# Q/K operand stacking for the split-precision attention scores: DRAM scratch layout, store and reload DMAs, and their semaphore counts

A Trainium2 kernel in raw Bass, reviewed for correctness before it was run.

## The reference

~~~python
import numpy as np
import jax
import jax.numpy as jnp
def _softmax(x, axis=-1):
    return jax.nn.softmax(x, axis=axis)
def _gelu(x):
    return jax.nn.gelu(x, approximate=True)
def _silu(x):
    return jax.nn.silu(x)
def _sigmoid(x):
    return jax.nn.sigmoid(x)
def _layernorm(x, axis=-1, eps=1e-05):
    m = jnp.mean(x, axis=axis, keepdims=True)
    v = jnp.var(x, axis=axis, keepdims=True)
    return (x - m) / jnp.sqrt(v + eps)
def _scatter_add(tgt, idx, src, axis=0):
    return tgt.at[idx].add(src)
def _segment_sum(src, seg, n):
    return jax.ops.segment_sum(src, seg, n)
kernel_name = 'mk_pixart_resid_d1_seqx_r4_b0005e'
def setup_inputs(seed: int=0):
    np.random.seed(seed)
    _w = jnp.asarray
    def _rec_inputs():
        import jax
        import jax.numpy as jnp
        _rk = jax.random.key(seed)
        x = -0.0002928 + 1 * jax.random.normal(jax.random.fold_in(_rk, 1), (16, 128, 512), jnp.float32)
        _lenS = 128 - jax.random.randint(jax.random.fold_in(_rk, 7), (16,), 0, max(1, 128 // 4) + 1, jnp.int32)
        _lenS2 = 128 - jax.random.randint(jax.random.fold_in(_rk, 8), (16,), 0, max(1, 128 // 4) + 1, jnp.int32)
        _ctx_2048P = jax.random.normal(jax.random.fold_in(_rk, 11), (16, 16, 512), jnp.float32)
        _ctx_2048c = jax.random.dirichlet(jax.random.fold_in(_rk, 511), 0.3 * jnp.ones((16,), jnp.float32), (16, 128))
        _ctx_2048t = jnp.einsum('bsk,bkd->bsd', _ctx_2048c, _ctx_2048P)
        _ctx_2048t = _ctx_2048t * jax.lax.rsqrt(jnp.mean(jnp.square(_ctx_2048t)) + 1e-12) * 0.953939
        ctx_2048 = -1.39393e-06 + 0.999914 * (_ctx_2048t + 0.3 * jax.random.normal(jax.random.fold_in(_rk, 611), (16, 128, 512), jnp.float32))
        itok_B_779_1933 = jax.random.randint(jax.random.fold_in(_rk, 12), (16,), 779, 1934, jnp.int32)
        return (x, ctx_2048, itok_B_779_1933)
    x, ctx_2048, itok_B_779_1933 = _rec_inputs()
    def _L0_xcond_setup():
        import jax, jax.numpy as jnp
        import numpy as np
        NUM_HEADS = 8
        HEAD_DIM = 64
        AVG_K_LENGTH = 20
        SCALE = 1.0 / (HEAD_DIM ** 0.5 * float(np.log(AVG_K_LENGTH)))
        key = jax.random.key(seed)
        k1, k2, k3, k4 = jax.random.split(key, 4)
        B, HD, LQ, LK = (4, NUM_HEADS * HEAD_DIM, 512, 512)
        q = jax.random.normal(k1, (B, HD, LQ), dtype=jnp.float32)
        k = jax.random.normal(k2, (B, HD, LK), dtype=jnp.float32)
        v = jax.random.normal(k3, (B, HD, LK), dtype=jnp.float32)
        k_length = jax.random.randint(k4, (B,), 128, LK + 1, dtype=jnp.int32)
        return {'q': q, 'k': k, 'v': v, 'k_length': k_length}
    _L0_xcond_all = _L0_xcond_setup()
    _L0_xcond_in = {k: v for k, v in _L0_xcond_all.items() if k in ()}
    del _L0_xcond_all
    def _L0_ffn_setup():
        import jax, jax.numpy as jnp
        import numpy as np
        NUM_ACT = 2
        key = jax.random.key(seed)
        k1, k2, k3, k4, k5 = jax.random.split(key, 5)
        B, S, D, I, E = (4, 128, 512, 1024, 8)
        x = jax.random.normal(k1, (B, S, D), dtype=jnp.float32)
        gate_w = jax.random.normal(k2, (E, D), dtype=jnp.float32) * 0.02
        w1 = jax.random.normal(k3, (E, I, D), dtype=jnp.float32) * 0.02
        w2 = jax.random.normal(k4, (E, D, I), dtype=jnp.float32) * 0.02
        w3 = jax.random.normal(k5, (E, I, D), dtype=jnp.float32) * 0.02
        return {'x': x, 'gate_w': gate_w, 'w1': w1, 'w2': w2, 'w3': w3}
    _L0_ffn_all = _L0_ffn_setup()
    _L0_ffn_in = {k: v for k, v in _L0_ffn_all.items() if k in ('gate_w', 'w1', 'w2', 'w3')}
    del _L0_ffn_all
    return {'x': x, 'ctx_2048': ctx_2048, 'itok_B_779_1933': itok_B_779_1933, 'L0_ffn_gate_w': _L0_ffn_in['gate_w'], 'L0_ffn_w1': _L0_ffn_in['w1'], 'L0_ffn_w2': _L0_ffn_in['w2'], 'L0_ffn_w3': _L0_ffn_in['w3']}
def reference(x, ctx_2048, itok_B_779_1933, L0_ffn_gate_w, L0_ffn_w1, L0_ffn_w2, L0_ffn_w3):
    import jax
    import jax.numpy as jnp
    def _L0_xcond_ref(q, k, v, k_length):
        import jax, jax.numpy as jnp
        import numpy as np
        NUM_HEADS = 8
        HEAD_DIM = 64
        AVG_K_LENGTH = 20
        SCALE = 1.0 / (HEAD_DIM ** 0.5 * float(np.log(AVG_K_LENGTH)))
        b, hd, lq = q.shape
        lk = k.shape[-1]
        d = hd // NUM_HEADS
        qh = q.reshape(b, NUM_HEADS, d, lq)
        kh = k.reshape(b, NUM_HEADS, d, lk)
        vh = v.reshape(b, NUM_HEADS, d, lk)
        s = SCALE * jnp.log(k_length.astype(jnp.float32))[:, None, None, None]
        attn = jnp.einsum('bhdq,bhdk->bhqk', qh, kh)
        attn = jax.nn.softmax(s * attn, axis=-1)
        out = jnp.einsum('bhqk,bhdk->bhdq', attn, vh)
        return out.reshape(b, hd, lq)
    def _L0_ffn_ref(x, gate_w, w1, w2, w3):
        import jax, jax.numpy as jnp
        import numpy as np
        NUM_ACT = 2
        B, S, D = x.shape
        xt = x.reshape(-1, D)
        scores = jnp.einsum('ti,ei->te', xt, gate_w)
        probs = jax.nn.softmax(scores, axis=-1)
        expert_weights, expert_indices = jax.lax.top_k(probs, NUM_ACT)
        expert_weights = expert_weights / expert_weights.sum(axis=-1, keepdims=True)
        x1 = jax.nn.silu(jnp.einsum('ti,eoi->teo', xt, w1))
        x3 = jnp.einsum('ti,eoi->teo', xt, w3)
        expert_outs_all = jnp.einsum('teo,eio->tei', x1 * x3, w2)
        sel = jnp.take_along_axis(expert_outs_all, expert_indices[:, :, None], axis=1)
        out = jnp.einsum('tai,ta->ti', sel, expert_weights)
        return out.reshape(B, S, D)
    x = x + _L0_xcond_ref(_layernorm(x, axis=-1), ctx_2048, ctx_2048, itok_B_779_1933)
    x = x + _L0_ffn_ref(_layernorm(x, axis=-1), L0_ffn_gate_w, L0_ffn_w1, L0_ffn_w2, L0_ffn_w3)
    return x
_drawn_inputs = setup_inputs
def setup_inputs(seed=0):
    import zlib
    import numpy as np
    out = dict(_drawn_inputs(seed))
    spreads = {}
    factors = {}
    for name, (base, spread) in spreads.items():
        noise = np.random.default_rng([zlib.crc32(name.encode()), seed]).standard_normal(out[name].shape)
        drawn = base * np.exp(spread * noise) if base else spread * noise
        out[name] = jnp.asarray(drawn.astype(out[name].dtype))
    for name, factor in factors.items():
        out[name] = (out[name] * factor).astype(out[name].dtype)
    return out
~~~

## The kernel before

This version passed the check below.

Parts that the change does not touch are left out, as marked.

~~~python
from contextlib import ExitStack
import numpy as np
import concourse.bass as bass
from concourse import mybir
ALU = mybir.AluOpType
ACT = mybir.ActivationFunctionType
F32 = mybir.dt.float32
BF16 = mybir.dt.bfloat16
I32 = mybir.dt.int32
U32 = mybir.dt.uint32
AX_X = mybir.AxisListType.X
P = 128
LOOP_FIRST, LOOP_LAST = 2, 6
LEAD = 5
ENGINE_STEPS = {"prep": 14, "z": 4, "route_a": 6, "route_b": 5}
class Batch:
    def __init__(self, pair, parity, low, high):
        self.pair, self.parity = pair, parity
        self.low, self.high = low, high
    @property
    def n(self):
        return self.pair * 2 + self.parity
    def plus(self, k):
        p = self.parity + k
        return Batch(self.pair + p // 2, p % 2, self.low + k, self.high + k)
    def within(self, first, last):
        inside = first <= self.low and self.high <= last
        assert inside or self.high < first or self.low > last
        return inside
class Steps:
    def __init__(self, wait, sem, index, each):
        self.wait, self.sem, self.index, self.each, self.done = wait, sem, index, each, 0
    def step(self, instruction):
        self.done += 1
        instruction.then_inc(self.sem, 1)
        self.wait(self.sem, self.index * self.each + self.done)
    def end(self):
        assert self.done == self.each, (self.done, self.each)
def build(nc, x, ctx_kv, lengths, wpack, gate_t, out):
    B, HD, L = x.shape
    LK = ctx_kv.shape[2]
    H = 8
    DH = HD // H
    E, _, WLEN = wpack.shape
    D = L
    I = WLEN // (3 * D // P)
    KD, KI = D // P, I // P
    assert WLEN == KD * I * 2 + KI * D and HD == P and L == LK == 512
    SCALE = 1.0 / (64 ** 0.5 * float(np.log(20)))
    EPS = 1e-5
    TOK = B * P
    REG = TOK + P
    T = (2 * TOK + E * (P - 1)) // P
    CH = 1024
    NCH = WLEN // CH
    KROWS, MROW = 6 * DH, 6 * DH
    pd = nc.dram_tensor("parts_dram", [B, P, 6, L], BF16, kind="Internal").ap()
    zs = nc.dram_tensor("slots_dram", [E * REG, D], F32, kind="Internal").ap()
    ys = nc.dram_tensor("expert_out_dram", [T * P, D], F32, kind="Internal").ap()
    sums_dram = nc.dram_tensor("sums_dram", [B, H, L], F32, kind="Internal").ap()
    recips_dram = nc.dram_tensor("recips_dram", [B, H, L], F32, kind="Internal").ap()
    maxima_dram = nc.dram_tensor("maxima_dram", [B, 2, H * L], BF16, kind="Internal").ap()
    with ExitStack() as cx:
        def sb(name, shape, dt):
            return cx.enter_context(nc.sbuf_tensor(name, shape, dt))
        def pb(name, shape, dt=F32):
            return cx.enter_context(nc.psum_tensor(name, shape, dt))
        def sem(name):
            return cx.enter_context(nc.semaphore(name))
        xres = sb("xres", [P, B, L], F32)
        W = sb("W", [P, 2 * 2 * WLEN], BF16)
        stage = sb("stage", [P, 2, CH], F32)
        ident = sb("ident", [P, P], F32)
        numbers = sb("numbers", [P, E], F32)
        first_rows = sb("first_rows", [P, E], F32)
        scores2 = sb("scores2", [P, B, 2], F32)
        experts2 = sb("experts2", [P, B, 2], F32)
        rows = sb("rows", [P, B, 2], F32)
        half = 2 * WLEN
        probs = W[:, half:half + 16384].bitcast(F32).rearrange("p (b j k q) -> p b j k q", b=2, j=4, k=2)
        ks = W[:, half + 16384:half + 24576].rearrange("p (b h k) -> p b h k", b=2, h=H)
        U = sb("U", [P, 11264], F32)
        qs = U[:, 0:4096].bitcast(BF16).rearrange("p (b h q) -> p b h q", b=2, h=H)
        parts = U[:, 4096:7168].bitcast(BF16).rearrange("p (b c q) -> p b c q", b=2, c=6)
        vt = U[:, 7168:9216].rearrange("p (b k h c) -> p b k h c", b=2, k=4, h=H)
        cin = U[:, 9216:10240].rearrange("p (b k) -> p b k", b=2)
# ... lines 87 to 150 left out
        hTp = [sc[0], sc[1]]
        names = """setup numbered consts rows_set gate_in len_in ln_ready sb_ready chain table_chain prep_steps z_steps
            route_a_steps route_b_steps pd_out sums_out rec_out m_out den_in rec_in m_in cv_in p1_ready p1_used scores_ready
            exp_done pv_done og_ready vt_ps vt_ready u_ready us_ready r_ready t_ready x1_ready x1_kept zt_ps zt_ready
            gate_ready gate_used mask_ready rank_ready rank_used idx_ready rec_ready st1_steps
            st2_steps st1_ready st2_ready prep_done z_ready mt_ready m_steps m_ready chunk_steps w_ready
            tab_ready zero_out tiles_done xt_ps xt_hi xt_lo up_ready silu_done h_ready ht_ps ht_hi ht_lo
            yb_ready pool_held dve_held sp_held gexp_ready gate_w_ready comb_steps comb_done out_done attn_done routed cnt_ready zero_ready""".split()
        S = {n: sem(n) for n in names}
        loads = [sem(f"loads{i}") for i in range(2)]
        st_in = [[sem(f"stack{i}{j}") for j in range(2)] for i in range(2)]
        slots_out = [sem(f"slots_out{i}") for i in range(2)]
        w_in = [sem(f"w_in{i}") for i in range(2)]
        xrow_in = [sem(f"xrow_in{i}") for i in range(2)]
        y_out = [sem(f"y_out{i}") for i in range(2)]
        g_in = [sem(f"g_in{i}") for i in range(4)]
        def slots(engine, body):
            for b in range(-3, 2 * LOOP_FIRST):
                body(Batch(b // 2, b % 2, b, b))
            with engine.Fori(LOOP_FIRST, LOOP_LAST) as i:
                for par in range(2):
                    body(Batch(i, par, 2 * LOOP_FIRST + par, 2 * LOOP_LAST - 2 + par))
            for b in range(2 * LOOP_LAST, B + 2):
                body(Batch(b // 2, b % 2, b, b))
        N_CONST = 10
        block = cx.enter_context(nc.Block())
        @block.sync
        def _(sp):
            sp.dma_start(len_i[:, :], lengths.partition_broadcast(P)).then_inc(S["len_in"], 16)
            sp.dma_start(gw[:, :, :], gate_t.rearrange("(k p) e -> p k e", p=P)).then_inc(S["gate_in"], 16)
            sp.wait_ge(S["consts"], N_CONST)
            def reload(b, half_h):
                heads = slice(4 * half_h, 4 * half_h + 4)
                src = pd[bass.ds(b.n, 1)].rearrange("o p c q -> (o p) c q") \
                    .rearrange("(h d) c q -> c d h q", h=H)
                row = 0
                for n in (3, 2, 1):
                    for c in range(n):
                        r = row + DH * c
                        sp.dma_start(qs[r:r + DH, b.parity, heads, :], src[c, :, heads, :]) \
                            .then_inc(st_in[b.parity][half_h], 16)
                        sp.dma_start(ks[r:r + DH, b.parity, heads, :], src[3 + 3 - n, :, heads, :]) \
                            .then_inc(st_in[b.parity][half_h], 16)
                    row += DH * n
            def slot(b):
                nb = b.plus(1)
                if nb.within(0, B - 1):
                    if b.within(1, B):
                        sp.wait_ge(S["scores_ready"], b.n * 32)
                    reload(nb, 1)
                lb = b.plus(3)
                if lb.within(0, B - 1):
                    if b.within(-1, B):
                        sp.wait_ge(S["prep_done"], b.n + 2)
                    sp.dma_start(xres[:, bass.ds(lb.n, 1), :], x[bass.ds(lb.n, 1)].rearrange("o p q -> p o q")) \
                        .then_inc(loads[lb.parity], 16)
                    sp.dma_start(cin[:, lb.parity, :], ctx_kv[bass.ds(lb.n, 1)].rearrange("o p q -> p (o q)")) \
                        .then_inc(loads[lb.parity], 16)
                pv, pbt = b.plus(-1), b.plus(2)
                behind, ahead2 = pv.within(0, B - 1), pbt.within(0, B - 1)
                if behind:
                    sp.wait_ge(S["og_ready"], b.n * 2)
                    for g in range(2):
                        sp.dma_start(sums_dram[bass.ds(pv.n, 1), 4 * g:4 * g + 4].rearrange("o h q -> (o h) q"),
                                     og[16:113:32, g, :]).then_inc(S["sums_out"], 16)
                    sp.wait_ge(S["sums_out"], b.n * 32)
                    sp.dma_start(den[:, :], sums_dram[bass.ds(pv.n, 1)].rearrange("o h (p f) -> (o h p) f", f=32)) \
                        .then_inc(S["den_in"], 16)
                if ahead2:
                    sp.wait_ge(S["prep_done"], b.n + 3)
                    sp.dma_start(pd[bass.ds(pbt.n, 1)].rearrange("o p c q -> p (o c) q"),
                                 parts[:, pbt.parity]).then_inc(S["pd_out"], 16)
                if behind:
                    sp.wait_ge(S["rec_ready"], b.n)
                    sp.dma_start(recips_dram[bass.ds(pv.n, 1)].rearrange("o h (p f) -> (o h p) f", f=32),
                                 rden[:, :]).then_inc(S["rec_out"], 16)
                    sp.wait_ge(S["rec_out"], b.n * 16)
                    sp.nop().then_inc(S["sp_held"], 1)
                    if b.within(2, B):
                        sp.wait_ge(S["r_ready"], b.n - 1)
                    sp.dma_start(r8[:, :], recips_dram[bass.ds(pv.n, 1)].rearrange("o h q -> (o h) q")) \
                        .then_inc(S["rec_in"], 16)
                if ahead2:
                    sp.wait_ge(S["pd_out"], b.n * 16 + 48)
                    sp.nop().then_inc(S["sp_held"], 1)
                    if b.within(0, B - 1):
                        sp.wait_ge(S["scores_ready"], b.n * 32 + 16)
                    reload(pbt, 0)
                if nb.within(0, B - 1):
                    sp.wait_ge(S["m_ready"], b.n + 2)
                    sp.dma_start(maxima_dram[bass.ds(nb.n, 1)].rearrange("o s (c q) -> c (o s) q", q=P),
                                 mrow[:, :, :]).then_inc(S["m_out"], 16)
                    sp.wait_ge(S["m_out"], b.n * 16 + 32)
                    sp.dma_start(qs[MROW:MROW + 2, nb.parity],
                                 maxima_dram[bass.ds(nb.n, 1)].rearrange("o s (h q) -> (o s) h q", h=H)) \
                        .then_inc(S["m_in"], 16)
                if pbt.within(0, B - 1):
                    if nb.within(0, B - 1):
                        sp.wait_ge(S["vt_ps"], b.n + 2)
                    sp.dma_start(cv[:, :], ctx_kv[bass.ds(pbt.n, 1)].rearrange("o p q -> p (o q)")) \
                        .then_inc(S["cv_in"], 16)
            slots(sp, slot)
            sp.wait_ge(S["zero_ready"], 1)
            for e in range(E):
                r = sp.value_load(etab[0:1, 0, e:e + 1], min_val=0, max_val=E * REG - P)
                sp.dma_start(zs[bass.ds(r, P), :], cv[:, :]).then_inc(S["zero_out"], 16)
            sp.wait_ge(S["zero_out"], 16 * E)
            for i in range(2):
                sp.wait_ge(slots_out[i], 32 * (B // 2))
            sp.wait_ge(S["tab_ready"], 1)
            def load_tile(t, par):
# ... lines 262 to 284 left out
        def _(pool):
            g = nc.gpsimd
            def hold(semaphore, value):
                pool.wait_ge(semaphore, value)
                g.nop().then_inc(S["pool_held"], 1)
# ... lines 290 to 294 left out
            g.memset(vt, 0.0).then_inc(k, 1)
            hold(k, 5)
            c = S["consts"]
            g.affine_select(out=ident[:, :], in_=ident[:, :], compare_op=ALU.not_equal, fill=1.0, base=0,
                            pattern=[[-1, P]], channel_multiplier=1).then_inc(c, 1)
            for gr in range(2):
                v = selu[:, gr, :].rearrange("p (h d) -> p h d", h=H)
                g.affine_select(out=v, in_=v, compare_op=ALU.not_equal, fill=1.0, base=128 * gr,
                                pattern=[[-32, H], [-1, DH]], channel_multiplier=1).then_inc(c, 1)
            v = selb[:, :].rearrange("p (h d) -> p h d", h=H)
            g.affine_select(out=v, in_=v, compare_op=ALU.not_equal, fill=1.0, base=0,
                            pattern=[[-1, H], [0, DH]], channel_multiplier=1).then_inc(c, 1)
            g.affine_select(out=ltri[:, :], in_=ltri[:, :], compare_op=ALU.is_gt, fill=0.0, base=0,
                            pattern=[[1, P]], channel_multiplier=-1).then_inc(c, 1)
            g.memset(onesb[:, :], 1.0).then_inc(c, 1)
            g.memset(vt[:, :, :, :, DH:DH + 1], 1.0).then_inc(c, 1)
            g.memset(nm[:, :, :], 0.0).then_inc(c, 1)
            g.memset(mhalf[:, :], -0.5).then_inc(c, 1)
            g.memset(zero[:, :], 0.0).then_inc(c, 1)
            g.iota(tio_i[:, :], pattern=[[1, T]], base=0, channel_multiplier=0).then_inc(S["numbered"], 1)
            hold(c, N_CONST)
            def high_low(steps, dst_hi, dst_lo, src, tmp=None, moving=False):
                if moving:
                    steps.step(g.tensor_tensor(dst_hi, src, zero[:, :].to_broadcast(src.shape), ALU.add))
                else:
                    steps.step(g.tensor_scalar(dst_hi, src, 1.0, 0.0, ALU.mult, ALU.add))
                steps.step(g.tensor_tensor(tmp if tmp is not None else dst_lo, src, dst_hi, ALU.subtract))
            def split_chunk(dst_half, col, n, n_pair, par, moving=False):
                steps = Steps(hold, S["chunk_steps"], n, 2)
                hold(w_in[par], n_pair * 16 + 16)
                base = dst_half * half
                high_low(steps, W[:, bass.ds(col + base, CH)], W[:, bass.ds(col + (base + WLEN), CH)],
                         stage[:, par, :], moving=moving)
                steps.end()
            def slot(b):
                pbt = b.plus(2)
                if pbt.within(0, B - 1):
                    st = Steps(hold, S["prep_steps"], pbt.n, ENGINE_STEPS["prep"])
                    hold(S["st1_ready"], b.n + 3)
                    if pbt.within(0, 0):
                        hold(S["sb_ready"], 1)
                    if pbt.within(2, B - 1):
                        hold(S["pd_out"], b.n * 16 + 16)
                    mean, var = mv1[:, pbt.parity, 0:1], mv1[:, pbt.parity, 1:2]
                    st.step(g.tensor_scalar(psc[:, 0:1], var, EPS, 1.0, ALU.add, ALU.mult))
                    st.step(g.tensor_tensor(psc[:, 1:2], psc[:, 0:1], mhalf[:, :], ALU.pow))
                    st.step(g.tensor_tensor(psc[:, 2:3], psc[:, 1:2], sb_col[:, bass.ds(pbt.n, 1)], ALU.mult))
                    st.step(g.tensor_scalar(psc[:, 3:4], mean, -1.0, 0.0, ALU.mult, ALU.add))
                    st.step(g.tensor_tensor(norm[:, :], xres[:, bass.ds(pbt.n, 1), :].rearrange("p o q -> p (o q)"),
                                            psc[:, 3:4].to_broadcast([P, L]), ALU.add))
                    st.step(g.tensor_scalar(norm[:, :], norm[:, :], psc[:, 2:3], 0.0, ALU.mult, ALU.add))
                    pt = parts[:, pbt.parity]
                    for c0, src in ((0, norm[:, :]), (3, cin[:, pbt.parity, :])):
                        high_low(st, pt[:, c0, :], None, src, rest[:, :])
                        high_low(st, pt[:, c0 + 1, :], pt[:, c0 + 2, :], rest[:, :])
                    st.end()
                    g.nop().then_inc(S["prep_done"], 1)
                if b.within(1, 1):
                    for n in range(2):
                        pool.dma_start(stage[:, n, :], wpack[0, :, n * CH:(n + 1) * CH]).then_inc(w_in[n], 16)
                if b.within(2, 1 + NCH):
                    n = b.n - 2
                    split_chunk(0, n * CH, n, b.pair - 1, b.parity, moving=True)
                    if b.within(2, NCH - 1):
                        pool.dma_start(stage[:, b.parity, :], wpack[0, :, bass.ds((n + 2) * CH, CH)]) \
                            .then_inc(w_in[b.parity], 16)
                    if b.within(1 + NCH, 1 + NCH):
                        g.nop().then_inc(S["w_ready"], 1)
                pv2 = b.plus(-2)
                if pv2.within(0, B - 1):
                    hold(S["idx_ready"], b.n - 1)
                    for a in range(2):
                        pool.indirect_dma_start(
                            out=zs[:, :], out_offset=bass.IndirectOffsetOnAxis(ap=idx[:, b.parity, a:a + 1], axis=0),
                            in_=z[:, b.parity, :], in_offset=None).then_inc(slots_out[b.parity], 16)
                pv = b.plus(-1)
                if pv.within(0, B - 1):
                    hold(S["t_ready"], b.n)
                    if pv.within(1, B - 1):
                        hold(S["x1_kept"], b.n - 1)
                    xr = xres[:, bass.ds(pv.n, 1), :].rearrange("p o q -> p (o q)")
                    g.tensor_tensor(x1[:, :], xr, tb[:, :], ALU.add).then_inc(S["x1_ready"], 1)
                    hold(S["st2_ready"], b.n)
                    st = Steps(hold, S["z_steps"], pv.n, ENGINE_STEPS["z"])
                    if pv.within(2, B - 1):
                        hold(S["zt_ps"], b.n - 2)
                        hold(slots_out[pv.parity], pv.pair * 32)
                    st.step(g.tensor_scalar(zsc[:, 0:1], mv2[:, 1:2], EPS, 1.0, ALU.add, ALU.mult))
                    st.step(g.tensor_tensor(zsc[:, 1:2], zsc[:, 0:1], mhalf[:, :], ALU.pow))
# ... lines 384 to 388 left out
            def expert(e, e_par, n0):
# ... lines 390 to 392 left out
                for ch in range(NCH):
                    split_chunk(e_par, ch * CH, n0 + ch, (n0 + ch - ch % 2) // 2 if isinstance(n0, int)
                                else e * (NCH // 2) + ch // 2, ch % 2)
                    if ch + 2 < NCH:
                        pool.dma_start(stage[:, ch % 2, :], wpack[bass.ds(e, 1), :, (ch + 2) * CH:(ch + 3) * CH]
                                       .rearrange("o p c -> p (o c)")).then_inc(w_in[ch % 2], 16)
                g.nop().then_inc(S["w_ready"], 1)
            hold(S["attn_done"], 1)
            expert(1, 1, NCH)
            hold(S["tab_ready"], 1)
            with pool.Fori(1, E // 2) as i:
                for par in range(2):
                    e = i * 2 + par
                    last = pool.value_load(etab[0:1, 1, bass.ds(e - 2, 1)], min_val=1, max_val=T + 1)
                    hold(S["tiles_done"], last)
                    expert(e, par, e * NCH)
            hold(y_out[0], 16 * ((T + 1) // 2))
            hold(y_out[1], 16 * (T // 2))
            def gather(b, r):
                for a in range(2):
                    pool.indirect_dma_start(
                        out=gb[:, r, a, :], out_offset=None, in_=ys[:, :],
                        in_offset=bass.IndirectOffsetOnAxis(ap=fidx[:, b, a:a + 1], axis=0)) \
                        .then_inc(g_in[r], 16)
            for b in range(B):
                if b >= 4:
                    hold(S["comb_done"], b - 3)
                gather(b, b % 4)
        @block.scalar
        def _(act):
# ... lines 423 to 427 left out
            def slot(b):
                nb, pv, pv2 = b.plus(1), b.plus(-1), b.plus(-2)
                full, behind = b.within(0, B - 1), pv.within(0, B - 1)
                def exps(w, us_):
                    if not full:
                        return
                    for u in us_:
# ... lines 435 to 438 left out
                        s.activation(probs[:, w % 2, j, kk, :], sc[u % 2][:, :], ACT.Exp) \
                            .then_inc(S["exp_done"], 1)
                def take_out(bb, gr):
                    act.wait_ge(S["pv_done"], bb.n * 4 + 2 * gr + 2)
                    if bb.within(1, B - 1):
                        act.wait_ge(S["u_ready"], bb.n)
                        act.wait_ge(S["sums_out"], bb.n * 32)
                    s.activation(og[:, gr, :], ob[:, :], ACT.Copy).then_inc(S["og_ready"], 1)
                exps(0, range(0, 1))
# ... lines 448 to 456 left out
                if nb.within(0, B - 1):
                    act.wait_ge(S["vt_ps"], b.n + 2)
                    s.activation(vt[:, nb.parity, :, :, 0:DH], misc[:, :].rearrange("p (k h d) -> p k h d", k=4, h=H),
                                 ACT.Copy).then_inc(S["vt_ready"], 1)
                exps(1, range(0, 4))
# ... lines 462 to 479 left out
            def x_high(t, par):
                act.wait_ge(S["xt_ps"], t + 1)
                s.activation(xT[:, par, 0], misc[:, :].rearrange("p (k t) -> p k t", k=KD), ACT.Copy) \
                    .then_inc(S["xt_hi"], 1)
            def tile(t, par, first=False, last=False):
                if not first:
                    act.wait_ge(S["h_ready"], t * 2)
# ... lines 487 to 503 left out
        def _(dve):
            v = nc.vector
            v.memset(ks[96:128], 0.0).then_inc(S["rows_set"], 1)
            v.memset(qs[96:128], 0.0).then_inc(S["rows_set"], 1)
            dve.wait_ge(S["rows_set"], 2)
            v.memset(ks[96:98], 1.0).then_inc(S["rows_set"], 1)
            dve.wait_ge(S["ln_ready"], 2)
            v.tensor_scalar(sb_col[:, :], sb_col[:, :], SCALE, None, ALU.mult).then_inc(S["sb_ready"], 1)
# ... lines 512 to 523 left out
            def slot(b):
                nb, pv, pv2, ahead2 = b.plus(1), b.plus(-1), b.plus(-2), b.plus(2)
                def maxima(ks_):
                    for i in ks_:
# ... lines 528 to 531 left out
                        if k == 0 and bb.within(2, B - 1):
                            dve.wait_ge(S["mt_ready"], bb.n - 1)
                        dve.wait_ge(S["p1_ready"], bb.n * 16 + (k + 1))
                        v.tensor_reduce(nm[:, bb.parity, 2 * k:2 * k + 2],
                                        p1[k % 2][:, :].rearrange("p (c k) -> p c k", c=2), AX_X, ALU.max,
# ... lines 537 to 539 left out
                if routes:
                    a_steps = Steps(dve.wait_ge, S["route_a_steps"], pv2.n, ENGINE_STEPS["route_a"])
                    dve.wait_ge(S["gate_ready"], b.n - 1)
                    two = experts2[:, bass.ds(pv2.n, 1), :].rearrange("p o a -> p (o a)")
# ... lines 544 to 559 left out
                if routes:
                    b_steps = Steps(dve.wait_ge, S["route_b_steps"], pv2.n, ENGINE_STEPS["route_b"])
                    dve.wait_ge(S["rank_ready"], b.n - 1)
                    b_steps.step(v.tensor_tensor(place[:, 2, :], misc[:, 0:E], first_rows[:, :], ALU.add))
# ... lines 564 to 568 left out
                if routes:
                    row = rows[:, bass.ds(pv2.n, 1), :].rearrange("p o a -> p (o a)")
                    b_steps.step(v.tensor_reduce(row, place[:, 0:2, :], AX_X, ALU.add))
                    if b.within(4, B + 1):
                        dve.wait_ge(slots_out[pv2.parity], pv2.pair * 32)
                    v.nop().then_inc(S["dve_held"], 1)
                    b_steps.step(v.tensor_copy(idx[:, b.parity, :], row))
# ... lines 576 to 585 left out
                if lb.within(0, B - 1):
                    dve.wait_ge(loads[lb.parity], lb.pair * 32 + 32)
                    if lb.within(2, B - 1):
                        dve.wait_ge(S["prep_done"], b.n + 2)
# ... lines 590 to 631 left out
            link(v.memset(cv[:, :], 0.0))
            link(v.tensor_tensor(c3, numbers[:, :].unsqueeze(1).to_broadcast([P, 2 * B, E]),
                                 experts2[:, :, :].rearrange("p b a -> p (b a)").unsqueeze(2).to_broadcast([P, 2 * B, E]), ALU.is_equal))
            dve.wait_ge(S["cnt_ready"], 1)
            cnt = misc[:, 0:E]
            link(v.tensor_tensor(zero_rows, cnt, first_rows[:, :], ALU.add))
            link(v.tensor_copy(etab[:, 0, :], zero_rows))
            v.nop().then_inc(S["zero_ready"], 1)
            link(v.tensor_tensor(k3, cnt.unsqueeze(2).to_broadcast([P, E, B]),
                                 tio[:, 1, 0:B].unsqueeze(1).to_broadcast([P, E, B]), ALU.is_gt))
            link(v.tensor_reduce(tiles, k3, AX_X, ALU.add))
            link(v.tensor_tensor(upto[:, :, :], upto[:, :, :], tiles.unsqueeze(1).to_broadcast([P, E, E]), ALU.mult))
            link(v.tensor_reduce(cum, upto[:, :, :], AX_X, ALU.add))
            link(v.tensor_scalar(etab[:, 1, :], cum, 1.0, None, ALU.add))
            link(v.tensor_tensor(t3, tio[:, 0, :].unsqueeze(2).to_broadcast([P, T, E - 1]),
                                 cum[:, 0:E - 1].unsqueeze(1).to_broadcast([P, T, E - 1]), ALU.is_ge))
            link(v.tensor_reduce(expt, t3, AX_X, ALU.add))
            link(v.tensor_scalar(tab[:, 2, :], expt, 1.0, None, ALU.add))
            link(v.tensor_copy(tab[:, 1, :], expt))
            link(v.tensor_scalar(tab[:, 1, :], tab[:, 1, :], 1, None, ALU.bitwise_and))
            link(v.tensor_scalar(delta, tiles, -float(P), float(REG), ALU.mult, ALU.add))
            link(v.tensor_tensor(t3, t3, delta[:, 0:E - 1].unsqueeze(1).to_broadcast([P, T, E - 1]), ALU.mult))
            link(v.tensor_reduce(row_t, t3, AX_X, ALU.add))
            link(v.tensor_tensor(row_t, row_t, tio[:, 1, :], ALU.add))
# ... lines 656 to 658 left out
            link(v.scalar_tensor_tensor(base, tbase, -float(P), first_rows[:, :], ALU.mult, ALU.add))
            link(v.tensor_tensor(c3, c3, base.unsqueeze(1).to_broadcast([P, 2 * B, E]), ALU.mult))
            link(v.tensor_reduce(at_base, c3, AX_X, ALU.add))
            link(v.tensor_tensor(fidx[:, :, :], rows[:, :, :], at_base.rearrange("p (b a) -> p b a", a=2), ALU.subtract))
# ... lines 663 to 670 left out
            def take_y(t, par, early=False):
# ... lines 672 to 674 left out
                v.tensor_copy(yb[:, par, :], ob[:, :]).then_inc(S["yb_ready"], 1)
            def tile(t, par, first=False, last=False, early=False):
                if not first:
                    dve.wait_ge(S["ht_ps"], t)
                for n in range(2):
# ... lines 680 to 682 left out
                if not last:
                    x_low(t + 1, 1 - par)
                if not first:
                    take_y(t - 1, 1 - par, early)
                for n in range(2):
# ... lines 688 to 690 left out
            x_low(0, 0)
            tile(0, 0, first=True)
            tile(1, 1, early=True)
            tile(2, 0, early=True)
# ... lines 695 to 701 left out
            with dve.Fori(0, B // 4) as i:
                for r in range(4):
                    b = i * 4 + r
                    dve.wait_ge(g_in[r], i * 32 + 32)
                    xr = xres[:, bass.ds(b, 1), :].rearrange("p o q -> p (o q)")
                    v.scalar_tensor_tensor(xr, gb[:, r, 0, :], gate[:, 0, bass.ds(b, 1)], xr, ALU.mult, ALU.add) \
                        .then_inc(S["comb_steps"], 1)
                    dve.wait_ge(S["comb_steps"], b + 2)
                    v.scalar_tensor_tensor(xr, gb[:, r, 1, :], gate[:, 1, bass.ds(b, 1)], xr, ALU.mult, ALU.add) \
                        .then_inc(S["comb_done"], 1)
        @block.tensor
        def _(pe):
            m = nc.tensor
            pe.wait_ge(S["consts"], N_CONST)
            pe.wait_ge(S["rows_set"], 3)
            pe.wait_ge(S["gate_in"], 16)
            def slot(b):
                nb, pv, pv2 = b.plus(1), b.plus(-1), b.plus(-2)
                full, ahead = b.within(0, B - 1), nb.within(0, B - 1)
                behind = pv.within(0, B - 1)
                def rows_unit(i):
                    k = (i + LEAD) % 16
                    bb = nb if i + LEAD < 16 else b.plus(2)
                    if not bb.within(0, B - 1):
                        return
                    hh, qh = k // 2, k % 2
                    if k % 8 == 0:
                        pe.wait_ge(st_in[bb.parity][k // 8], bb.pair * 192 + 192)
                    if k >= 2 or bb.within(1, B - 1):
                        pe.wait_ge(S["p1_used"], bb.n * 16 + (k - 1))
                    for c in range(2):
                        q0 = (2 * qh + c) * P
                        ins = m.matmul(p1[k % 2][:, c * 512:(c + 1) * 512], qs[0:KROWS, bb.parity, hh, q0:q0 + P],
                                       ks[0:KROWS, bb.parity, hh, :], start=True, stop=True)
                    ins.then_inc(S["p1_ready"], 1)
                def score(w, u):
                    j, kk = u // 2, u % 2
                    h, kc = 4 * (w // 2) + j, 2 * (w % 2) + kk
                    if w == 0 and u == 0:
                        pe.wait_ge(S["m_in"], b.n * 16 + 16)
                    if w or u >= 2 or b.within(1, B - 1):
                        pe.wait_ge(S["exp_done"], b.n * 32 + (8 * w + u - 1))
                    m.matmul(sc[u % 2][:, :], ks[:, b.parity, h, kc * P:(kc + 1) * P], qs[:, b.parity, h, :],
                             start=True, stop=True).then_inc(S["scores_ready"], 1)
                def values(bb, w, kk):
                    if kk == 0:
                        pe.wait_ge(S["exp_done"], bb.n * 32 + 8 * (w + 1))
                        if w == 0:
                            pe.wait_ge(S["vt_ready"], bb.n + 1)
                        if w == 2 or (w == 0 and bb.within(1, B - 1)):
                            pe.wait_ge(S["og_ready"], bb.n * 2 + w // 2)
                    kc = 2 * (w % 2) + kk
                    for j in range(4):
                        ins = m.matmul(ob[32 * j:32 * j + 32, :], vt[:, bb.parity, kc, 4 * (w // 2) + j, :],
                                       probs[:, w % 2, j, kk, :], start=(kc == 0), stop=(kc == 3))
                    if kk == 1:
                        ins.then_inc(S["pv_done"], 1)
                reader = (S["zt_ready"], b.n - 1) if pv2.within(0, B - 1) else \
                    (S["m_ready"], b.n + 1) if full else None
                for w in range(4):
                    for u in range(8):
# ... lines 763 to 773 left out
                        if u in (3, 6):
                            kk = 0 if u == 3 else 1
                            if w == 0 and behind:
                                values(pv, 3, kk)
                            if w > 0 and full:
                                values(b, w - 1, kk)
                        if (w, u) == (0, 7) and ahead:
                            pe.wait_ge(S["cv_in"], b.n * 16 + 32)
# ... lines 782 to 823 left out
            pe.wait_ge(S["rank_used"], B)
            pe.wait_ge(S["route_b_steps"], ENGINE_STEPS["route_b"] * B)
            m.matmul(misc[:, 0:E], onesb[:, :], mask_sum[:, :], start=True, stop=True).then_inc(S["cnt_ready"], 1)
            pe.wait_ge(S["tab_ready"], 1)
            m.nop().then_inc(S["tiles_done"], 1)
            def x_tile(t, par, first=False):
                pe.wait_ge(xrow_in[par], (t - par) * 8 + 16)
                if not first:
                    pe.wait_ge(S["xt_lo"], t)
                for k in range(KD):
# ... lines 834 to 842 left out
            def half_of(t):
                e = pe.value_load(tab[0:1, 1, bass.ds(t, 1)], min_val=0, max_val=1)
                return e * half
            def up_tile(t, par, first=False):
                ready = pe.value_load(tab[0:1, 2, bass.ds(t, 1)], min_val=1, max_val=E)
                off = half_of(t)
                pe.wait_ge(S["w_ready"], ready)
                pe.wait_ge(S["xt_lo"], t + 1)
                for n in range(2):
                    if not first:
                        pe.wait_ge(S["h_ready"], t * 2 - 1 + n)
                    for wn in range(2):
                        ins = split_products(up[n][wn], xT[:, par], off, KD, I, wn * KD * I + n * 512)
                    ins.then_inc(S["up_ready"], 1)
            def down_tile(t, par, first=False):
                off = half_of(t)
                pe.wait_ge(S["ht_lo"], t * 2 + 2)
                if not first:
                    pe.wait_ge(S["yb_ready"], t)
                ins = split_products(ob[:, :], hT[:, par], off, KI, D, 2 * KD * I)
                ins.then_inc(S["tiles_done"], 1)
            def h_tile(t, par, first=False):
                pe.wait_ge(S["h_ready"], t * 2 + 2)
                if not first:
                    pe.wait_ge(S["ht_lo"], t * 2)
                for k in range(KI):
                    ins = m.transpose(hTp[k // 4][:, (k % 4) * P:(k % 4 + 1) * P], hbuf[:, k * P:(k + 1) * P], ident[:, :])
                ins.then_inc(S["ht_ps"], 1)
            def tile(t, par, last=False, second=False):
                up_tile(t, par)
                if not last:
                    x_tile(t + 1, 1 - par)
                down_tile(t - 1, 1 - par, first=second)
                h_tile(t, par)
            x_tile(0, 0, first=True)
# ... lines 878 to 888 left out
def kernel(x, ctx_2048, itok_B_779_1933, L0_ffn_gate_w, L0_ffn_w1, L0_ffn_w2, L0_ffn_w3):
# ... lines 890 to 904 left out
    args = [nc.dram_tensor(n, a.shape, mybir.dt.from_np(a.dtype), kind="ExternalInput").ap() for n, a in arrays.items()]
    out = nc.dram_tensor("out_dram", arrays["x_dram"].shape, F32, kind="ExternalOutput").ap()
# ... lines 907 to 910 left out
~~~

## The change

The six-row-block stacks that the score matmuls contract over are now laid out in the DRAM scratch by the store, with repeated parts written there directly. Each half-batch reload then becomes one 96-partition DMA for `qs` and one for `ks`, in place of twelve 16-partition DMAs. The query half of the store starts as soon as its three parts exist, without waiting for the whole preparation. The waits on `pd_out` and `st_in` are rescaled to the new DMA counts.

~~~diff
--- before.py
+++ after.py
@@ -53,9 +53,9 @@
     T = (2 * TOK + E * (P - 1)) // P
     CH = 1024
     NCH = WLEN // CH
     KROWS, MROW = 6 * DH, 6 * DH
-    pd = nc.dram_tensor("parts_dram", [B, P, 6, L], BF16, kind="Internal").ap()
+    pd = nc.dram_tensor("parts_dram", [B, 2, P, 6, L], BF16, kind="Internal").ap()
     zs = nc.dram_tensor("slots_dram", [E * REG, D], F32, kind="Internal").ap()
     ys = nc.dram_tensor("expert_out_dram", [T * P, D], F32, kind="Internal").ap()
     sums_dram = nc.dram_tensor("sums_dram", [B, H, L], F32, kind="Internal").ap()
     recips_dram = nc.dram_tensor("recips_dram", [B, H, L], F32, kind="Internal").ap()
@@ -180,19 +180,19 @@
             sp.dma_start(gw[:, :, :], gate_t.rearrange("(k p) e -> p k e", p=P)).then_inc(S["gate_in"], 16)
             sp.wait_ge(S["consts"], N_CONST)
             def reload(b, half_h):
                 heads = slice(4 * half_h, 4 * half_h + 4)
-                src = pd[bass.ds(b.n, 1)].rearrange("o p c q -> (o p) c q") \
-                    .rearrange("(h d) c q -> c d h q", h=H)
-                row = 0
-                for n in (3, 2, 1):
-                    for c in range(n):
-                        r = row + DH * c
-                        sp.dma_start(qs[r:r + DH, b.parity, heads, :], src[c, :, heads, :]) \
-                            .then_inc(st_in[b.parity][half_h], 16)
-                        sp.dma_start(ks[r:r + DH, b.parity, heads, :], src[3 + 3 - n, :, heads, :]) \
-                            .then_inc(st_in[b.parity][half_h], 16)
-                    row += DH * n
+                for n, stacked in enumerate((qs, ks)):
+                    sp.dma_start(stacked[0:KROWS, b.parity, heads, :],
+                                 pd[bass.ds(b.n, 1), n, 4 * DH * half_h:4 * DH * (half_h + 1)].rearrange(
+                                     "o (h d) c q -> (o d c) h q", h=4)).then_inc(st_in[b.parity][half_h], 16)
+            def store_parts(b, n):
+                dst = pd[bass.ds(b.n, 1), n].rearrange("o p c q -> (o p) c q")
+                src = parts[:, b.parity]
+                for first, count, part in ((0, 3, 0), (3, 2, 1), (5, 1, 2)):
+                    values = src[:, 0:count, :] if n == 0 else \
+                        src[:, 3 + part:4 + part, :].to_broadcast([P, count, L])
+                    sp.dma_start(dst[:, first:first + count, :], values).then_inc(S["pd_out"], 16)
             def slot(b):
                 nb = b.plus(1)
                 if nb.within(0, B - 1):
                     if b.within(1, B):
@@ -207,8 +207,11 @@
                     sp.dma_start(cin[:, lb.parity, :], ctx_kv[bass.ds(lb.n, 1)].rearrange("o p q -> p (o q)")) \
                         .then_inc(loads[lb.parity], 16)
                 pv, pbt = b.plus(-1), b.plus(2)
                 behind, ahead2 = pv.within(0, B - 1), pbt.within(0, B - 1)
+                if ahead2:
+                    sp.wait_ge(S["prep_steps"], (b.n + 2) * ENGINE_STEPS["prep"] + 10)
+                    store_parts(pbt, 0)
                 if behind:
                     sp.wait_ge(S["og_ready"], b.n * 2)
                     for g in range(2):
                         sp.dma_start(sums_dram[bass.ds(pv.n, 1), 4 * g:4 * g + 4].rearrange("o h q -> (o h) q"),
@@ -217,10 +220,9 @@
                     sp.dma_start(den[:, :], sums_dram[bass.ds(pv.n, 1)].rearrange("o h (p f) -> (o h p) f", f=32)) \
                         .then_inc(S["den_in"], 16)
                 if ahead2:
                     sp.wait_ge(S["prep_done"], b.n + 3)
-                    sp.dma_start(pd[bass.ds(pbt.n, 1)].rearrange("o p c q -> p (o c) q"),
-                                 parts[:, pbt.parity]).then_inc(S["pd_out"], 16)
+                    store_parts(pbt, 1)
                 if behind:
                     sp.wait_ge(S["rec_ready"], b.n)
                     sp.dma_start(recips_dram[bass.ds(pv.n, 1)].rearrange("o h (p f) -> (o h p) f", f=32),
                                  rden[:, :]).then_inc(S["rec_out"], 16)
@@ -230,9 +232,9 @@
                         sp.wait_ge(S["r_ready"], b.n - 1)
                     sp.dma_start(r8[:, :], recips_dram[bass.ds(pv.n, 1)].rearrange("o h q -> (o h) q")) \
                         .then_inc(S["rec_in"], 16)
                 if ahead2:
-                    sp.wait_ge(S["pd_out"], b.n * 16 + 48)
+                    sp.wait_ge(S["pd_out"], b.n * 96 + 288)
                     sp.nop().then_inc(S["sp_held"], 1)
                     if b.within(0, B - 1):
                         sp.wait_ge(S["scores_ready"], b.n * 32 + 16)
                     reload(pbt, 0)
@@ -333,9 +335,9 @@
                     hold(S["st1_ready"], b.n + 3)
                     if pbt.within(0, 0):
                         hold(S["sb_ready"], 1)
                     if pbt.within(2, B - 1):
-                        hold(S["pd_out"], b.n * 16 + 16)
+                        hold(S["pd_out"], b.n * 96 + 96)
                     mean, var = mv1[:, pbt.parity, 0:1], mv1[:, pbt.parity, 1:2]
                     st.step(g.tensor_scalar(psc[:, 0:1], var, EPS, 1.0, ALU.add, ALU.mult))
                     st.step(g.tensor_tensor(psc[:, 1:2], psc[:, 0:1], mhalf[:, :], ALU.pow))
                     st.step(g.tensor_tensor(psc[:, 2:3], psc[:, 1:2], sb_col[:, bass.ds(pbt.n, 1)], ALU.mult))
@@ -725,9 +727,9 @@
                     if not bb.within(0, B - 1):
                         return
                     hh, qh = k // 2, k % 2
                     if k % 8 == 0:
-                        pe.wait_ge(st_in[bb.parity][k // 8], bb.pair * 192 + 192)
+                        pe.wait_ge(st_in[bb.parity][k // 8], bb.pair * 32 + 32)
                     if k >= 2 or bb.within(1, B - 1):
                         pe.wait_ge(S["p1_used"], bb.n * 16 + (k - 1))
                     for c in range(2):
                         q0 = (2 * qh + c) * P
~~~

## The check

The check is the build for the chip, then a run in the instruction-level simulator with its race detector on. The run must end, and the outputs must be finite and agree with the reference within bounds. The ways it can end:

A. it passes
B. a data race: two accesses to the same memory (SBUF, PSUM or DRAM) that nothing orders, a PSUM bank conflict among them
C. a semaphore race: a wait that different increments can meet, or an increment or clear that is not ordered with a wait and can change what the wait sees
D. deadlock or hang: instructions wait on each other for ever, whether the build finds the cycle, the simulator stops, or the run times out
E. NaN or inf turns up in an output or on the way
F. wrong values: finite, but they differ from the reference by more than the check allows
G. a read of memory that was never written or still holds another tile's data, or an access out of bounds
H. the build refuses the kernel: no space, an operand or instruction that the hardware rules do not allow, or a check of the builder such as low-precision accumulation
I. the chip stops the program with an error

## The review, before the run

**Layout.** H = 8, DH = 16, KROWS = 96.
- The old reload put block s at rows 16s+d. Its q parts were 0,1,2,0,1,0 against k parts 0,0,0,1,1,2.
- `store_parts` writes slots 0–2, 3–4 and 5. For n = 0 it takes `src[:, 0:count, :]`, giving 0,1,2 / 0,1 / 0. For n = 1 it takes part 3 three times, 4 twice and 5 once. The pairs are the same.
- The reload uses `"o (h d) c q -> (o d c) h q"`, so the row is 6d+c for both `qs` and `ks`. Only the contraction order changes, and it changes alike in both operands.
- Rows 96–97 (maxima and ones) and 98–127 (zeros) keep their places.
- `4 * DH * half_h` is 64·half, which matches heads 4·half to 4·half+3.

**Shapes and build.**
- The source is [96, 4, 512] and so is the destination. Strides 6L and L merge to L over 96.
- Merging a size-1 `o` whose stride does not fit has a precedent in `sums_dram[..., 4 * g:4 * g + 4].rearrange("o h q -> (o h) q")`.
- A middle-dimension `to_broadcast` is already used on `tiles.unsqueeze(1)`. The Trainium skill's "DMA: Bandwidth & Descriptors" page lets a DMA source repeat elements; only destinations must not. All dtypes are bf16, so there is no cast.

**Early store.** `prep_steps` must reach `(b.n + 2) * 14 + 10`.
- Preparation runs six scalar and normalisation steps. The query pair of `high_low` calls adds four, so step 10 is the write of `pt[:, 2, :]`.
- Each step is followed by `hold` on its own count, so value 14n+10 means exactly that steps 1–10 of batch n are complete.
- While these DMAs read `parts` 0–2, Pool writes parts 3–5 of the same parity. The bytes are disjoint.
- The key store still waits for `prep_done`.

**`pd_out`.** There are six DMAs, so 96 per batch.
- SP waits for `b.n * 96 + 288` = 96(b+3), which covers batches 0 to b+2. At b = −2 this is 96.
- Pool waits for 96(b+1) before overwriting the parity last stored for batch b.
- SP waits for the full count each slot before the next slot's stores, so batch b+1 cannot fill in for batch b.

**`st_in`.** Two DMAs give 32 per reload, for each parity and half. PE waits for `bb.pair * 32 + 32`. The same parity and half is not reloaded until the `scores_ready` waits, which are unchanged.

**`pd` in DRAM.** Each batch has its own region. All 2·128·6·512 elements are written before either half reload, so no unwritten element is read. The three stores of one operand interleave within a row, but no byte is shared.

**Deadlock.** This place deserves the least trust. SP now waits for preparation of b+2 before sending the sums of b−1, and `take_out(b, 0)` needs those sums through `sums_out`.
- Preparation is the first work in Pool slot b. It needs `st1_ready` ≥ b+3, which DVE supplies in slot b−1, and `pd_out` for batch b, which SP completes in slot b−2.
- It also needs Pool slot b−1 to finish. That rests on `t_ready` ≥ b−1, `st2_ready` ≥ b−1 and `idx_ready` ≥ b−2, all products of slot b−1.
- PE and ScalarE slot b−1 need SP only through slot b−1. The input load for b+3 is issued before the new wait.
- At b = −2 the wait is for 10. Batch 0 was loaded at b = −3, so Pool can proceed.
- No cycle appears. The old order already held `rec_out` behind the full preparation.

**Numerics.** The same six products are summed in fp32, and row maxima use the same row order as the scores. The difference is rounding only.

**Residual doubt.** The left-out lines could hold another wait on these counts. Reuse of the buffers after attention is already ordered through reload, PE and later stages. A detector that used bounding ranges for the interleaved DRAM writes could also object, but the bytes are disjoint.

Chances: A 0.87, B 0.04, C 0.02, D 0.03, E 0.005, F 0.015, G 0.005, H 0.01, I 0.005.

Forecast: A

## The result

The version passed the check.

## Which parts matter

Each of these was run through the same check:

- the change without its part at lines 221 to 222 (from `sp.dma_start(pd[bass.ds(pbt.n, 1)].rearrange("o p c q -> p (o c) q"),`) of the kernel before: was refused by the build ("ValueError: Input dims and shape must have the same length. input_dims = [["o"], ["p"], ["c"], ["q"]], input_shape = [1, 2, 128, 6, 512] /   line 177, in build: @block.sync /   line 255, in _: slots(sp, slot)")
- the change without its part at lines 234 to 234 (from `sp.wait_ge(S["pd_out"], b.n * 16 + 48)`) of the kernel before: failed with a semaphore race ("SemaphoreRace: SP (I-68) waits for semaphore $114 pd_out >= 16, which can be met by SP (I-60) (incremented it to 16) and also by SP (I-66) (incremented it to 96): on hardware the wait may pass after either.")

## Why

**Counts on `pd_out`.** `store_parts` issues three DMAs per operand, so a batch adds 6 × 16 = 96.
- In slot b SP waits for `b.n * 96 + 288`, which is 96(b+3). At b = −2, the first slot that stores, that is 96.
- The run that kept `b.n * 16 + 48` decides this place. There the first wait is for 16, and the tool reports that it "can be met by SP (I-60) (incremented it to 16) and also by SP (I-66) (incremented it to 96)".
- Those two figures confirm the 96 per batch. They also show that the old number no longer names a completed store.
- SP passes this wait before the next slot's `store_parts(pbt, 0)`, so two batches never have increments outstanding together.

**Reuse of `parts`.** Pool waits `hold(S["pd_out"], b.n * 96 + 96)` before preparing batch b+2, which has the parity of batch b. The value 96(b+1) covers all six stores of batches 0 to b. The old `b.n * 16 + 16` would have named a count inside batch 0's store at b = 0 (not run).

**Early query store.** SP waits for `(b.n + 2) * ENGINE_STEPS["prep"] + 10`.
- Preparation makes six steps, then the two query `high_low` calls make four. The tenth step writes `pt[:, 2, :]`.
- `Steps.step` waits for each increment before the next instruction, so the value stands for exactly ten finished steps.
- What Pool writes afterwards, parts 3 to 5, is disjoint from `src[:, 0:count, :]`. The key store still waits for `prep_done`.
- A wait for 9 would have let the store read part 2 while Pool wrote it (not run).

**Layout.** Store and reload have to agree.
- The slots hold q parts 0,1,2,0,1,0 against k parts 0,0,0,1,1,2, the six products of the old reload.
- The reload puts slot c of dimension d at row 6d+c in both `qs` and `ks`. The contraction order changes alike on both sides, and rows 96 and 97 stay put.
- With the old store left in, the build refuses its four-name `rearrange` on a slice of shape `[1, 2, 128, 6, 512]`. That shows the store must follow the new tensor. It does not test the pairing; the pass against the reference does.

**`st_in`.** Each reload is two DMAs, so PE waits for `bb.pair * 32 + 32`. With 192 kept, PE would stop at batch 0's first row unit after only 32 had arrived. SP's later reload of batch 2 into the same half stands behind `scores_ready`, which PE raises only after that row unit, so neither would move (not run).

**Order of waits.** SP now waits for part of the preparation of b+2 before sending the sums of b−1.
- That preparation is the first work in Pool's slot b. Its input was loaded in SP's slot b−1, and the `pd_out` value it needs was reached in SP's slot b−2.
- ScalarE's `take_out` in slot b waits for `sums_out`, but Pool's preparation does not wait for that slot of ScalarE.

**Not settled.** No run isolates the early-store wait, the `st_in` rescale or the Pool wait. Part of the deadlock argument passes through lines left out above, and there only the pass closes it. Nothing shown measures speed.

## On a chip

By the Trainium skill's "DMA: Bandwidth & Descriptors" page, only a full completion count means that the data has landed, and a DMA source may repeat elements; the new waits ask for full counts and the zero-step broadcast is on the source side, so the ordering should carry over. No chip run is shown, so actual behaviour there and any gain from fewer reload DMAs and the earlier store are open.

## The review in hindsight

The forecast was right. The deciding step was the count: "There are six DMAs, so 96 per batch", with the wait evaluated at b = −2 as 96. The run with the old wait reports the same 96 after SP (I-66).

The companion line, "SP waits for the full count each slot before the next slot's stores", is what keeps two batches from sharing a count. The pairing check, slot by slot against the old loop, settled the values.

The review gave its least trust to the added SP wait and traced it through Pool's, PE's and ScalarE's previous slot. The code shown supports that trace in part, since the increments of `t_ready`, `st1_ready`, `st2_ready` and `idx_ready` stand in left-out lines, and the review said that left-out lines could hold another wait on these counts. It named no real fault and missed none.

## What to carry to other kernels

When one DMA is split into several, or several are merged, recompute every wait on that semaphore from the new number of increments, in every engine that waits, and evaluate the first trip with real numbers. A stale threshold may still be reachable and then names a half-finished transfer, which the run with the old wait shows being caught as a semaphore race. When a scratch layout changes, change its writer and reader together and compare the operand pairing slot by slot.
